# A change to a kernel

A Trainium2 kernel in Tile for eight cores. Each change is traced through the code before it is run; then its result is given, and at the end why.

## The inputs

From the reference program:

~~~python
kernel_name = 'mk_adj_resnorm_d2_adj_r2_97d3ad'
~~~

The reference program's inputs, by name, type and shape, before any split over the cores:

~~~text
x: bfloat16 [4096, 128]
adj: bfloat16 [4096, 4096]
L0_gnn_W_proj: bfloat16 [128, 128]
L0_gnn_b_proj: bfloat16 [128]
L0_gnn_W_gcn: bfloat16 [128, 128]
L0_gnn_b_gcn: bfloat16 [128]
L1_gnn_node_weight: bfloat16 [256, 128]
L1_gnn_node_bias: bfloat16 [128]
L1_gnn_edge_weight: bfloat16 [128, 128]
L1_gnn_edge_bias: bfloat16 [128]
~~~

## The kernel

This version passes the check below.

~~~python
import concourse.bass as bass
from concourse import mybir
from concourse.masks import make_identity
BF = mybir.dt.bfloat16
F32 = mybir.dt.float32
ALU = mybir.AluOpType
ACTF = mybir.ActivationFunctionType
ENG = mybir.EngineType
GROUPS = [list(range(8))]
EPS = 1e-5
TOP = 350
LIMIT = 350.0
def input_shard_spec():
    return {
        "adj": (("core_a", "core_b", "hbm"), None),
        "x": (("core_a", "core_b", "hbm"), None),
    }
def kernel(tc, ins, outs):
    nc = tc.nc
    adj, x, out = ins["adj"], ins["x"], outs[0]
    with (
        tc.sbuf_pool(name="big", bufs=1) as big,
        tc.sbuf_pool(name="const", bufs=1) as const,
        tc.sbuf_pool(name="work", bufs=2) as work,
        tc.psum_pool(name="pw", bufs=2) as pw,
    ):
        row = lambda v: v.rearrange("(a o) -> a o", a=1)
        at = [big.tile([128, 32, 256], BF, name=f"at{h}") for h in range(2)]
        pmt = [big.tile([128, 32 * 256 + 16 * h], BF, name=f"pm{h}") for h in range(2)]
        pm = [t[:, 0:8192].rearrange("p (k i) -> p k i", i=256) for t in pmt]
        nm = [big.tile([128, 32, 256], BF, name=f"nm{h}") for h in range(2)]
        nats = {0: big.tile([128, 4096], BF, name="nat0"), 1: big.tile([128, 4096], BF, name="nat1")}
        nats[2] = nats[0]
        xT = const.tile([128, 512], BF, name="xT")
        h2T = const.tile([128, 512], BF, name="h2T")
        Gm = const.tile([128, 4, 128], BF, name="Gm")
        G = big.tile([128, 8, 4, 128], BF, name="G")
        S = [big.tile([128, 32, 128], BF, name=f"S{q}") for q in range(2)] * 2
        wp = const.tile([128, 128], BF, name="wp")
        wg = const.tile([128, 128], BF, name="wg")
        bp = const.tile([128, 1], BF, name="bp")
        wr = const.tile([128, 3, 128], BF, name="wr")
        wl = const.tile([128, 3, 128], BF, name="wl")
        wd = const.tile([128, 5, 128], BF, name="wd")
        bg = const.tile([128, 128], BF, name="bg")
        bne = const.tile([128, 128], BF, name="bne")
        bnc = const.tile([128, 128], BF, name="bnc")
        diag = const.tile([128, 512], BF, name="diag")
        ones = const.tile([128, 128], BF, name="ones")
        ident = const.tile([128, 128], BF, name="ident")
        sel = const.tile([128, 2, 2, 128], BF, name="sel")
        xo = const.tile([128, 4, 128], BF, name="xo")
        mhalf = const.tile([128, 4], F32, name="mhalf")
        epst = const.tile([128, 1], F32, name="epst")
        warm = const.tile([128, 1], F32, name="warm")
        x1 = [const.tile([128, 128], BF, name=f"x1{q}") for q in range(4)]
        xp = [const.tile([128, 128], BF, name=f"xp{q}") for q in range(4)]
        every = [const.tile([128, 8, 128], BF, name=f"every{q}") for q in range(4)]
        def load_t(q):
            nc.sync.dma_start_transpose(
                out=at[q // 2][:, :, (q % 2) * 128:(q % 2 + 1) * 128],
                in_=adj[q * 128:(q + 1) * 128, :])
        def load_n(q, g):
            nc.sync.dma_start(out=nats[q][:, g * 1024:(g + 1) * 1024], in_=adj[q * 128:(q + 1) * 128, g * 1024:(g + 1) * 1024])
        def ln_a(src):
            st = work.tile([128, 6], F32, name="st")
            mv = work.tile([128, 2], F32, name="mv", bufs=4)
            ve = work.tile([128, 1], F32, name="ve")
            rs = work.tile([128, 1], F32, name="rs", bufs=4)
            nc.vector.bn_stats(st[:], src)
            nc.vector.bn_aggr(mv[:], st[:])
            nc.vector.tensor_scalar(ve[:], mv[:, 1:2], EPS, None, ALU.add)
            nc.gpsimd.tensor_tensor(rs[:], ve[:], mhalf[:, 0:1], ALU.pow)
            return mv, rs
        def u_piece(q, g):
            h, o = q // 2, (q % 2) * 128
            src = at[h][:, g * 8:g * 8 + 8, o:o + 128]
            r = work.tile([128, 8, 128], BF, name="r", bufs=2)
            u = work.tile([128, 8, 128], BF, name="u", bufs=4)
            nc.vector.tensor_scalar(r[:], src, 0.0, None, ALU.max)
            nc.vector.tensor_tensor(u[:], r[:], src, ALU.mult)
            nc.scalar.activation(S[q][:, g * 8:g * 8 + 8, :], u[:], ACTF.Tanh)
        l0 = {}
        def l0_mm(q, g):
            if g == 0:
                l0[q] = pw.tile([128, 512], F32, name="ps")
                nc.tensor.matmul(l0[q][:, :128], ones[:], bg[:], start=True, stop=False)
            for k in range(g * 8, g * 8 + 8):
                nc.tensor.matmul(l0[q][:, :128], S[q][:, k, :], G[:, k // 4, k % 4, :], start=False, stop=(k == 31))
        def l0_ln_a(q):
            ps = l0[q]
            y = work.tile([128, 128], F32, name="y", bufs=4)
            nc.vector.scalar_tensor_tensor(y[:], ps[:, :128], 0.0, xo[:, q, :], ALU.max, ALU.add)
            mv, rs = ln_a(y[:])
            return q, y, mv, rs
        def l0_ln_b(a):
            q, y, mv, rs = a
            nc.vector.tensor_scalar(xp[q][:, 1:128], y[:, 1:128], mv[:, 0:1], rs[:], ALU.subtract, ALU.mult)
            return lambda: nc.gpsimd.tensor_scalar(x1[q][:], y[:], mv[:, 0:1], rs[:], ALU.subtract, ALU.mult)
        def mask(eng, m, h, e):
            dst = (None, pm, nm)[m]
            v = lambda a: a[:].rearrange("p (r e) i -> p e r i", e=4)[:, e]
            if eng is nc.scalar:
                nc.scalar.activation(v(dst[h]), v(at[h]), ACTF.Sign)
            else:
                nc.vector.tensor_scalar(v(dst[h]), v(at[h]), 0.0, None, (ALU.is_gt, ALU.is_lt)[m - 1])
        def exchange(dst, src, pat):
            with tc.collective(replica_groups=GROUPS, shared_outs=[dst], sems=1) as cc:
                n = cc.remote_dma_broadcast_einops(dst, src, remote_sem=cc.sems[0], repeat=pat)
                cc.wait_inc(cc.sems[0], n, acquire=[dst])
        def evac(eng, dst, src):
            if eng is nc.scalar:
                nc.scalar.copy(dst, src)
            else:
                nc.vector.tensor_copy(dst, src)
        with tc.manual_schedule(engines={ENG.PE, ENG.DVE, ENG.Activation, ENG.SP}):
            with tc.psum_pool(name="pa", bufs=1, reuse_waits="tile") as pa:
                acc = [[pa.tile([128, 256], F32, name=f"acc{m}0")] for m in range(3)]
                mats = [at, pm, nm]
                def l1_mm(e, m, h, last=3):
                    for r in range(8):
                        nc.tensor.matmul(acc[m][h][:], every[e][:, r, :], mats[m][h][:, r * 4 + e, :],
                                         start=(e == 0 and r == 0), stop=(e == last and r == 7))
                nc.vector.memset(ones[:], 1.0)
                nc.vector.memset(epst[:], EPS)
                nc.sync.dma_start(out=xo[:], in_=x[:, :].rearrange("(t p) f -> p t f", p=128))
                nc.scalar.dma_start(out=wp[:], in_=ins["L0_gnn_W_proj"][:, :])
                nc.sync.dma_start(out=wg[:], in_=ins["L0_gnn_W_gcn"][:, :])
                make_identity(nc, ident[:])
                nc.gpsimd.dma_start(out=bp[:], in_=ins["L0_gnn_b_proj"].rearrange("(p a) -> p a", a=1))
                for g in range(4):
                    load_n(0, g)
                load_n(1, 0)
                nc.scalar.activation(warm[:], epst[:], ACTF.Tanh)
                nc.vector.memset(bg[:], 0.0)
                nc.vector.memset(mhalf[:], -0.5)
                for q in range(4):
                    nc.vector.memset(xp[q][:], 1.0)
                nc.vector.memset(bne[:], 0.0)
                nc.vector.memset(sel[:], 0.0)
                nc.gpsimd.dma_start(out=bg[0:1, :], in_=row(ins["L0_gnn_b_gcn"]))
                with tc.psum_pool(name="pe", bufs=1, reuse_waits="tile") as pe:
                    tps = {}
                    def tr(q, g):
                        tp = pe.tile([128, 8, 128], BF, name="tp", bufs=3)
                        for k in range(8):
                            kk = g * 8 + k
                            nc.tensor.transpose(tp[:, k, :], nats[q][:, kk * 128:(kk + 1) * 128], ident[:])
                        tps[q, g] = tp
                    def ev(eng, q, g):
                        o = (q % 2) * 128
                        evac(eng, at[q // 2][:, g * 8:(g + 1) * 8, o:o + 128], tps[q, g][:])
                    V, A = nc.vector, nc.scalar
                    def keep_warm(n):
                        for g in range(n):
                            nc.tensor.matmul(acc[2][0][:, 0:128], ones[:], ones[:], start=True, stop=True)
                    keep_warm(21)
                    tp = pe.tile([128, 8, 128], BF, name="tp", bufs=3)
                    for t in range(4):
                        nc.tensor.transpose(tp[:, t, :], xo[:, t, :], ident[:])
                    nc.vector.tensor_copy(xT[:], tp[:, 0:4, :].rearrange("p a b -> p (a b)"))
                    ps = pw.tile([128, 512], F32, name="ps")
                    nc.tensor.matmul(ps[:], wp[:], xT[:], start=True, stop=True)
                    nc.scalar.activation(h2T[:], ps[:], ACTF.Tanh, bias=bp[:])
                    tr(0, 0)
                    ev(V, 0, 0)
                    ps = pw.tile([128, 512], F32, name="ps")
                    for t in range(4):
                        nc.tensor.matmul(ps[:, t * 128:(t + 1) * 128], h2T[:, t * 128:(t + 1) * 128], wg[:], start=True, stop=True)
                    nc.scalar.copy(Gm[:].rearrange("p a b -> p (a b)"), ps[:])
                    exchange(G[:], Gm[:], "R p t o -> S p R t o")
                    tr(0, 1)
                    ev(A, 0, 1)
                    u_piece(0, 0)
                    nc.vector.memset(nats[1][:, 1024:1025], 0.0)
                    for g in (1, 2, 3):
                        load_n(1, g)
                    tr(0, 2)
                    tr(0, 3)
                    ev(V, 0, 2)
                    ev(A, 0, 3)
                    u_piece(0, 1)
                    u_piece(0, 2)
                    tr(1, 0)
                    u_piece(0, 3)
                    nc.vector.memset(nats[2][:, 0:1], 0.0)
                    for g in range(4):
                        load_n(2, g)
                    ev(V, 1, 0)
                    u_piece(1, 0)
                    keep_warm(10)
                    l0_mm(0, 0)
                    l0_mm(0, 1)
                    l0_mm(0, 2)
                    tr(1, 1)
                    l0_mm(0, 3)
                    ln0 = l0_ln_a(0)
                    ev(V, 1, 1)
                    tr(1, 2)
                    tr(1, 3)
                    fin0 = l0_ln_b(ln0)
                    ev(A, 1, 2)
                    ev(A, 1, 3)
                    u_piece(1, 1)
                    exchange(every[0][:], xp[0][:], "R p f -> S p R f")
                    load_t(3)
                    l0_mm(1, 0)
                    tr(2, 0)
                    tr(2, 1)
                    l1_mm(0, 0, 0)
                    l0_mm(1, 1)
                    tr(2, 2)
                    u_piece(1, 2)
                    u_piece(1, 3)
                    l0_mm(1, 2)
                    l0_mm(1, 3)
                    mask(V, 1, 0, 0)
                    mask(V, 2, 0, 0)
                    ev(V, 2, 0)
                    ev(A, 2, 1)
                    l1_mm(0, 1, 0)
                    tr(2, 3)
                    l1_mm(0, 2, 0)
                    ln1 = l0_ln_a(1)
                    ev(V, 2, 2)
                    ev(A, 2, 3)
                    mask(A, 2, 1, 0)
                    u_piece(2, 0)
                    mask(V, 1, 1, 0)
                    fin1 = l0_ln_b(ln1)
                    exchange(every[1][:], xp[1][:], "R p f -> S p R f")
                    nc.vector.memset(wr[:, 0, 0:1], 0.0)
                    nc.vector.memset(diag[:], 0.0)
                    u_piece(2, 1)
                with tc.psum_pool(name="pb", bufs=1, reuse_waits="tile") as pb:
                    for m in range(3):
                        acc[m].append(pb.tile([128, 256], F32, name=f"acc{m}1"))
                    for m in range(3):
                        l1_mm(0, m, 1)
                    mask(V, 1, 0, 1)
                    u_piece(2, 2)
                    u_piece(2, 3)
                    l1_mm(1, 0, 0)
                    l1_mm(1, 1, 0)
                    mask(V, 2, 0, 1)
                    for g in range(4):
                        l0_mm(2, g)
                    l1_mm(1, 2, 0)
                    mask(V, 1, 1, 1)
                    mask(A, 2, 1, 1)
                    for m in range(3):
                        l1_mm(1, m, 1)
                    u_piece(3, 0)
                    u_piece(3, 1)
                    ln2 = l0_ln_a(2)
                    u_piece(3, 2)
                    fin2 = l0_ln_b(ln2)
                    exchange(every[2][:], xp[2][:], "R p f -> S p R f")
                    u_piece(3, 3)
                    for g in range(4):
                        l0_mm(3, g)
                    mask(V, 1, 0, 2)
                    mask(V, 2, 0, 2)
                    mask(A, 2, 1, 2)
                    mask(V, 1, 0, 3)
                    ln3 = l0_ln_a(3)
                    mask(V, 2, 0, 3)
                    fin3 = l0_ln_b(ln3)
                    exchange(every[3][:], xp[3][:], "R p f -> S p R f")
                    for m in range(3):
                        l1_mm(2, m, 0)
                    l1_mm(2, 0, 1)
                    mask(A, 2, 1, 3)
                    fin0()
                    fin1()
                    fin2()
                    fin3()
                    pid = nc.gpsimd.partition_id()
                    nw, ew = ins["L1_gnn_node_weight"], ins["L1_gnn_edge_weight"]
                    nc.sync.dma_start(out=wr[:, 0, :], in_=ew[:, :])
                    nc.sync.dma_start(out=wr[:, 1:3, :], in_=nw.rearrange("(s p) o -> p s o", s=2))
                    nc.sync.dma_start(out=wl[:, 0, :], in_=ew[0:1, :].partition_broadcast(128))
                    for s in range(2):
                        nc.sync.dma_start(out=wl[:, 1 + s, :], in_=nw[s * 128:s * 128 + 1, :].partition_broadcast(128))
                    nc.sync.dma_start(out=bne[0:1, :], in_=row(ins["L1_gnn_node_bias"]))
                    nc.sync.dma_start(out=bne[1:2, :], in_=row(ins["L1_gnn_edge_bias"]))
                    flat = adj[:, :].flatten()
                    body = flat[bass.ds(pid * 512, 511 * 4097)].rearrange("(a b) -> a b", b=4097)[:, 0:1].rearrange("a b -> b a")
                    last = flat[bass.ds(pid * 512 + 511 * 4097, 1)].rearrange("(a b) -> a b", b=1)
                    with nc.allow_non_contiguous_dma(reason="diagonal"):
                        for r in range(2):
                            nc.gpsimd.dma_start(out=diag[r:r + 1, 0:511], in_=body)
                            nc.gpsimd.dma_start(out=diag[r:r + 1, 511:512], in_=last)
                    for s in range(2):
                        for t in range(2):
                            nc.vector.tensor_copy(sel[:, s, t, s * 64:(s + 1) * 64], ident[:].rearrange("p (c u) -> p u c", u=2)[:, t, :])
                    def center(dst, src, n):
                        nc.vector.tensor_reduce(wm[:, 0:n], src, op=ALU.add, axis=mybir.AxisListType.X)
                        for m in range(n):
                            nc.vector.scalar_tensor_tensor(dst[:, m, :], wm[:, m:m + 1].broadcast_to([128, 128]), -1.0 / 128, src[:, m, :], ALU.mult, ALU.add)
                    wm = const.tile([128, 4], F32, name="wm")
                    wf = const.tile([128, 4, 128], F32, name="wf")
                    nc.vector.tensor_tensor(wf[:, 0:3, :], wr[:], wl[:], ALU.subtract)
                    nc.vector.tensor_copy(wf[:, 3, :], bne[:])
                    center(wf, wf, 4)
                    nc.vector.tensor_copy(wd[:, 0:3, :], wf[:, 0:3, :])
                    nc.vector.tensor_tensor(wd[:, 3, :], wf[:, 1, :], wf[:, 2, :], ALU.add)
                    nc.vector.tensor_scalar(wd[:, 4, :], wf[:, 2, :], -1.0, None, ALU.mult)
                    nc.vector.tensor_copy(bnc[:], wf[:, 3, :])
                    mask(V, 1, 1, 2)
                    mask(V, 1, 1, 3)
                    allf = [const.tile([128, 8, 2, 128], BF, name=f"allf{h}") for h in range(2)]
                    nc.scalar.activation(warm[:], epst[:], ACTF.Sqrt)
                    xT3 = const.tile([128, 128], BF, name="xT3")
                    ym = const.tile([128, 128], BF, name="ym")
                    ya = const.tile([128, 8, 128], BF, name="ya")
                    flags = const.tile([1, 8, 2], BF, name="flags")
                    cnt = const.tile([1, 4], F32, name="cnt")
                    mine = const.tile([1, 2], BF, name="mine")
                    flag = const.tile([1, 1], mybir.dt.int32, name="flag")
                    ops, accs = {}, {}
                    with tc.collective(replica_groups=GROUPS, shared_outs=[a[:] for a in (*allf, flags, ya)], sems=3 + 4) as cc:
                        def bias(h, banks):
                            for t in range(2):
                                ops[h, t] = ps = banks[t][:, 0:128]
                                nc.tensor.matmul(ps, diag[:, h * 256:h * 256 + 256].rearrange("p (c u) -> p u c", u=2)[:, t, :], bnc[:], start=True, stop=False)
                                for s in range(2):
                                    nc.tensor.matmul(ps, sel[:, s, t, :], x1[h * 2 + s][:], start=False, stop=False)
                        def count(h):
                            nc.vector.tensor_reduce(cnt[:, h:h + 1], acc[1][h][0:1, :], op=ALU.max, axis=mybir.AxisListType.X)
                        def cp(eng, m, h):
                            if h not in accs:
                                accs[h] = work.tile([128, 3, 256], BF, name="accs")
                            evac(eng, accs[h][:, m, :], acc[m][h][:])
                        def proj(h, t, m, stop=None):
                            w = m if h == 0 or m == 0 else m + 2
                            nc.tensor.matmul(ops[h, t], accs[h][:, m, :].rearrange("p (c u) -> p u c", u=2)[:, t, :], wd[:, w, :], start=False, stop=(m == 2) if stop is None else stop)
                        def ln_out(cc, h, queues):
                            fin = work.tile([128, 2, 128], BF, name="fin")
                            sq = work.tile([128, 2, 128], BF, name="sq")
                            rs = work.tile([128, 2], F32, name="rs2")
                            for t in range(2):
                                nc.scalar.activation(sq[:, t, :], ops[h, t], ACTF.Square, accum_out=rs[:, t:t + 1])
                            nc.scalar.activation(rs[:], rs[:], ACTF.Sqrt, bias=epst[:], scale=1.0 / 128)
                            nc.vector.reciprocal(rs[:], rs[:])
                            nc.vector.tensor_scalar(fin[:, 0, :], ops[h, 0], rs[:, 0:1], None, ALU.mult)
                            nc.scalar.activation(fin[:, 1, :], ops[h, 1], ACTF.Copy, scale=rs[:, 1:2])
                            pieces = 1 if h == 0 else 4
                            n = 128 // pieces
                            for g in range(pieces):
                                sem, ps = cc.sems[h * (1 + g)], slice(g * n, g * n + n)
                                inc = cc.remote_dma_broadcast_einops(allf[h][ps], fin[ps], remote_sem=sem, repeat="R p t f -> S p R t f")
                                cc.wait_inc(sem, inc, acquire=[allf[h][ps]])
                            for g in range(pieces):
                                ps = slice(g * n, g * n + n)
                                queues[g % 2].dma_start(
                                    out=out[:, :].rearrange("(r h p t) f -> h p r (t f)", r=8, h=2, t=2)[h, ps],
                                    in_=allf[h][ps].rearrange("p r t f -> p r (t f)"))
                        ps = pw.tile([128, 1024], BF, name="ps")
                        nc.tensor.transpose(ps[:, 0:128], xp[3][:], ident[:])
                        nc.scalar.copy(xT3[:], ps[:, 0:128])
                        l1_mm(3, 1, 0)
                        l1_mm(3, 0, 0)
                        cp(A, 1, 0)
                        ps = pw.tile([128, 512], F32, name="ps")
                        nc.tensor.matmul(ps[:, 0:128], xT3[:], wd[:, 4, :], start=True, stop=True)
                        nc.scalar.copy(ym[:], ps[:, 0:128])
                        inc = cc.remote_dma_broadcast_einops(ya[:], ym[:], remote_sem=cc.sems[6], repeat="R p f -> S p R f")
                        cc.wait_inc(cc.sems[6], inc, acquire=[ya[:]])
                        l1_mm(3, 2, 0)
                        bias(0, [pw.tile([128, 512], F32, name="ps") for t in range(2)])
                        cp(V, 0, 0)
                        cp(V, 2, 0)
                        count(0)
                        l1_mm(2, 1, 1)
                        for t in range(2):
                            for m in (1, 0, 2):
                                proj(0, t, m)
                        ln_out(cc, 0, (nc.sync, nc.scalar))
                        l1_mm(2, 2, 1, 2)
                        cp(A, 2, 1)
                        l1_mm(3, 1, 1)
                        cp(A, 1, 1)
                        count(1)
                        nc.vector.tensor_scalar(mine[:], cnt[:, 0:2], LIMIT, None, ALU.is_gt)
                        inc = cc.remote_dma_broadcast_einops(flags[:], mine[:], remote_sem=cc.sems[5], repeat="R p f -> S p R f")
                        cc.wait_inc(cc.sems[5], inc, acquire=[flags[:]])
                        bias(1, [acc[0][0], acc[1][0]])
                        for t in range(2):
                            proj(1, t, 2, False)
                        l1_mm(3, 0, 1)
                        cp(V, 0, 1)
                        for t in range(2):
                            proj(1, t, 1, False)
                        def last(t, lo, hi):
                            for r in range(lo, hi):
                                nc.tensor.matmul(ops[1, t], mats[2][1][:, r * 4 + 3, :].rearrange("p (c u) -> p u c", u=2)[:, t, :], ya[:, r, :], start=False, stop=False)
                        last(0, 0, 8)
                        last(1, 0, 4)
                        proj(1, 0, 0, True)
                        last(1, 4, 8)
                        proj(1, 1, 0, True)
                        ln_out(cc, 1, (nc.sync, nc.scalar))
                        nc.vector.tensor_reduce(cnt[:, 2:3], flags[:].rearrange("p r f -> p (r f)"), op=ALU.max, axis=mybir.AxisListType.X)
                        nc.vector.tensor_copy(flag[:], cnt[:, 2:3])
                    over = nc.values_load(flag[0:1, 0:1], min_val=0, max_val=1)
                    with tc.If(over != 0):
                        filt, rem = pmt[0][:].bitcast(F32), pmt[1][:].bitcast(F32)
                        v8 = const.tile([128, 8], F32, name="v8")
                        nc.vector.memset(rem[:, 4096:4098], 2.0)
                        for q in range(4):
                            nc.gpsimd.dma_start(out=nats[0][:], in_=adj[q * 128:(q + 1) * 128, :])
                            nc.vector.tensor_scalar(rem[:, 0:4096], nats[0][:], 0.0, None, ALU.max)
                            nc.vector.tensor_tensor(rem[:, 0:4096], rem[:, 0:4096], nats[0][:], ALU.mult)
                            nc.scalar.activation(filt, rem[:, 0:4096], ACTF.Tanh)
                            nc.vector.tensor_copy(rem[:, 0:4096], filt)
                            nc.vector.memset(rem[:, 4096:4098], 2.0)
                            for i in range((TOP + 2) // 8):
                                nc.vector.max(v8[:], rem[:, 0:4098])
                                nc.vector.match_replace(rem[:, 0:4098], v8[:], rem[:, 0:4098], -1.0)
                            nc.vector.tensor_scalar(rem[:, 0:4096], rem[:, 0:4096], 0.0, None, ALU.max)
                            nc.vector.tensor_tensor(nats[1][:], filt, rem[:, 0:4096], ALU.subtract)
                            for g in range(4):
                                tp = pw.tile([128, 8, 128], BF, name="ps")
                                for k in range(8):
                                    kk = g * 8 + k
                                    nc.tensor.transpose(tp[:, k, :], nats[1][:, kk * 128:(kk + 1) * 128], ident[:])
                                nc.vector.tensor_copy(S[q][:, g * 8:(g + 1) * 8, :], tp[:])
                            for g in range(4):
                                l0_mm(q, g)
                            f = l0_ln_b(l0_ln_a(q))
                            f()
                            exchange(every[q][:], xp[q][:], "R p f -> S p R f")
                        for h in range(2):
                            for e in range(4):
                                mask(V, 1, h, e)
                        for h in range(2):
                            for m in range(3):
                                for e in range(4):
                                    l1_mm(e, m, h)
                        with tc.collective(replica_groups=GROUPS, shared_outs=[a[:] for a in allf], sems=1 + 4) as cc2:
                            for h in range(2):
                                accs[h] = work.tile([128, 3, 256], BF, name="accs")
                                for m in range(3):
                                    cp(V, m, h)
                                bias(h, [pw.tile([128, 512], F32, name="ps") for t in range(2)])
                                for t in range(2):
                                    for m in range(3):
                                        proj(h, t, m)
                                ln_out(cc2, h, (nc.gpsimd, nc.gpsimd))
~~~

## The check

Each version is built for the chip and then run in the instruction-level simulator with its race detector on. The run must end, and the outputs must be finite and agree with the reference within bounds. A version can fail by a data race, a semaphore race, a deadlock, NaN or inf, wrong values, a read of memory that it has not written, or a refusal by the build. The simulator fills memory that was never written with NaN and refuses most reads of bytes that still belong to an earlier tile. Tile gives a tile its slot at its first write; tiles of one tag take their slots in the order in which the code first writes them, while other ready work may be reordered; a deadlock over slots is found when the kernel is built.

## Change 1, to the kernel above

~~~diff
--- before.py
+++ after.py
@@ -81,12 +81,13 @@
             nc.vector.tensor_tensor(u[:], r[:], src, ALU.mult)
             nc.scalar.activation(S[q][:, g * 8:g * 8 + 8, :], u[:], ACTF.Tanh)
         l0 = {}
-        def l0_mm(q, g):
-            if g == 0:
+        def l0_mm(q, g, ts=(0, 1, 2, 3)):
+            if q not in l0:
                 l0[q] = pw.tile([128, 512], F32, name="ps")
                 nc.tensor.matmul(l0[q][:, :128], ones[:], bg[:], start=True, stop=False)
             for k in range(g * 8, g * 8 + 8):
-                nc.tensor.matmul(l0[q][:, :128], S[q][:, k, :], G[:, k // 4, k % 4, :], start=False, stop=(k == 31))
+                if k % 4 in ts:
+                    nc.tensor.matmul(l0[q][:, :128], S[q][:, k, :], G[:, k // 4, k % 4, :], start=False, stop=(k == 31))
         def l0_ln_a(q):
             ps = l0[q]
             y = work.tile([128, 128], F32, name="y", bufs=4)
@@ -112,14 +113,15 @@
             if eng is nc.scalar:
                 nc.scalar.copy(dst, src)
             else:
-                nc.vector.tensor_copy(dst, src)
-        with tc.manual_schedule(engines={ENG.PE, ENG.DVE, ENG.Activation, ENG.SP}):
+                eng.tensor_copy(dst, src)
+        with tc.manual_schedule(engines={ENG.PE, ENG.Pool, ENG.DVE, ENG.Activation, ENG.SP}):
             with tc.psum_pool(name="pa", bufs=1, reuse_waits="tile") as pa:
-                acc = [[pa.tile([128, 256], F32, name=f"acc{m}0")] for m in range(3)]
+                bank = [pa.tile([128, 512], F32, name=f"acc{m}0") for m in range(3)]
+                acc = [[b[:, 0:256]] for b in bank]
                 mats = [at, pm, nm]
                 def l1_mm(e, m, h, last=3):
                     for r in range(8):
-                        nc.tensor.matmul(acc[m][h][:], every[e][:, r, :], mats[m][h][:, r * 4 + e, :],
+                        nc.tensor.matmul(acc[m][h], every[e][:, r, :], mats[m][h][:, r * 4 + e, :],
                                          start=(e == 0 and r == 0), stop=(e == last and r == 7))
                 nc.vector.memset(ones[:], 1.0)
                 nc.vector.memset(epst[:], EPS)
@@ -141,8 +143,12 @@
                 nc.gpsimd.dma_start(out=bg[0:1, :], in_=row(ins["L0_gnn_b_gcn"]))
                 with tc.psum_pool(name="pe", bufs=1, reuse_waits="tile") as pe:
                     tps = {}
+                    spare = {(0, 3): 0, (1, 0): 1}
                     def tr(q, g):
-                        tp = pe.tile([128, 8, 128], BF, name="tp", bufs=3)
+                        if (q, g) in spare:
+                            tp = bank[spare[q, g]][:].bitcast(BF).rearrange("p (k i) -> p k i", i=128)
+                        else:
+                            tp = pe.tile([128, 8, 128], BF, name="tp", bufs=3)
                         for k in range(8):
                             kk = g * 8 + k
                             nc.tensor.transpose(tp[:, k, :], nats[q][:, kk * 128:(kk + 1) * 128], ident[:])
@@ -150,7 +156,20 @@
                     def ev(eng, q, g):
                         o = (q % 2) * 128
                         evac(eng, at[q // 2][:, g * 8:(g + 1) * 8, o:o + 128], tps[q, g][:])
-                    V, A = nc.vector, nc.scalar
+                    V, A, P = nc.vector, nc.scalar, nc.gpsimd
+                    def r_psum(eng, q, g):
+                        rr[q, g] = r = work.tile([128, 8, 128], BF, name="rp", bufs=2)
+                        if eng is nc.scalar:
+                            nc.scalar.activation(r[:], tps[q, g][:], ACTF.Relu)
+                        else:
+                            eng.tensor_scalar(r[:], tps[q, g][:], 0.0, None, ALU.max)
+                    def u_psum(q, g, eng=nc.vector):
+                        if (q, g) not in rr:
+                            r_psum(V, q, g)
+                        u = work.tile([128, 8, 128], BF, name="u", bufs=4)
+                        eng.tensor_tensor(u[:], rr[q, g][:], rr[q, g][:], ALU.mult)
+                        return lambda: nc.scalar.activation(S[q][:, g * 8:g * 8 + 8, :], u[:], ACTF.Tanh)
+                    rr = {}
                     def keep_warm(n):
                         for g in range(n):
                             nc.tensor.matmul(acc[2][0][:, 0:128], ones[:], ones[:], start=True, stop=True)
@@ -163,47 +182,52 @@
                     nc.tensor.matmul(ps[:], wp[:], xT[:], start=True, stop=True)
                     nc.scalar.activation(h2T[:], ps[:], ACTF.Tanh, bias=bp[:])
                     tr(0, 0)
-                    ev(V, 0, 0)
                     ps = pw.tile([128, 512], F32, name="ps")
                     for t in range(4):
                         nc.tensor.matmul(ps[:, t * 128:(t + 1) * 128], h2T[:, t * 128:(t + 1) * 128], wg[:], start=True, stop=True)
                     nc.scalar.copy(Gm[:].rearrange("p a b -> p (a b)"), ps[:])
-                    exchange(G[:], Gm[:], "R p t o -> S p R t o")
+                    for t in (0, 2):
+                        exchange(G[:, :, t:t + 2, :], Gm[:, t:t + 2, :], "R p t o -> S p R t o")
                     tr(0, 1)
-                    ev(A, 0, 1)
-                    u_piece(0, 0)
+                    tr(0, 2)
+                    tr(0, 3)
+                    u_psum(0, 0)()
+                    s01 = u_psum(0, 1, P)
+                    ev(A, 0, 0)
+                    u_psum(0, 2)()
+                    s01()
                     nc.vector.memset(nats[1][:, 1024:1025], 0.0)
                     for g in (1, 2, 3):
                         load_n(1, g)
-                    tr(0, 2)
-                    tr(0, 3)
-                    ev(V, 0, 2)
-                    ev(A, 0, 3)
-                    u_piece(0, 1)
-                    u_piece(0, 2)
+                    u_psum(0, 3)()
+                    nc.vector.memset(nats[2][:, 0:1], 0.0)
+                    for g in (0, 1):
+                        load_n(2, g)
+                    ev(V, 0, 3)
+                    ev(A, 0, 1)
                     tr(1, 0)
-                    u_piece(0, 3)
-                    nc.vector.memset(nats[2][:, 0:1], 0.0)
-                    for g in range(4):
-                        load_n(2, g)
-                    ev(V, 1, 0)
-                    u_piece(1, 0)
+                    u_psum(1, 0)()
                     keep_warm(10)
-                    l0_mm(0, 0)
-                    l0_mm(0, 1)
-                    l0_mm(0, 2)
-                    tr(1, 1)
+                    for ts in ((0, 1), (2, 3)):
+                        for g in range(3):
+                            l0_mm(0, g, ts)
                     l0_mm(0, 3)
                     ln0 = l0_ln_a(0)
-                    ev(V, 1, 1)
+                    tr(1, 1)
+                    ev(V, 0, 2)
                     tr(1, 2)
                     tr(1, 3)
                     fin0 = l0_ln_b(ln0)
+                    exchange(every[0][:], xp[0][:], "R p f -> S p R f")
+                    nc.vector.memset(nats[2][:, 2048:2049], 0.0)
+                    for g in (2, 3):
+                        load_n(2, g)
+                    load_t(3)
+                    ev(V, 1, 1)
+                    ev(A, 1, 0)
                     ev(A, 1, 2)
                     ev(A, 1, 3)
                     u_piece(1, 1)
-                    exchange(every[0][:], xp[0][:], "R p f -> S p R f")
-                    load_t(3)
                     l0_mm(1, 0)
                     tr(2, 0)
                     tr(2, 1)
@@ -234,7 +258,7 @@
                     u_piece(2, 1)
                 with tc.psum_pool(name="pb", bufs=1, reuse_waits="tile") as pb:
                     for m in range(3):
-                        acc[m].append(pb.tile([128, 256], F32, name=f"acc{m}1"))
+                        acc[m].append(pb.tile([128, 256], F32, name=f"acc{m}1")[:])
                     for m in range(3):
                         l1_mm(0, m, 1)
                     mask(V, 1, 0, 1)
@@ -331,7 +355,7 @@
                         def cp(eng, m, h):
                             if h not in accs:
                                 accs[h] = work.tile([128, 3, 256], BF, name="accs")
-                            evac(eng, accs[h][:, m, :], acc[m][h][:])
+                            evac(eng, accs[h][:, m, :], acc[m][h])
                         def proj(h, t, m, stop=None):
                             w = m if h == 0 or m == 0 else m + 2
                             nc.tensor.matmul(ops[h, t], accs[h][:, m, :].rearrange("p (c u) -> p u c", u=2)[:, t, :], wd[:, w, :], start=False, stop=(m == 2) if stop is None else stop)
~~~

### Trace

1. The diff in order.
   - `l0_mm` gains `ts`. Its test `if g == 0` becomes `if q not in l0`, which touches `l0` and tag `ps` of `pw` (bufs=2).
   - `evac` uses `eng.tensor_copy`.
   - `ENG.Pool` joins the manual schedule.
   - `acc` becomes views of `bank`, three full-bank PSUM tiles in `pa`.
   - `tr(0,3)` and `tr(1,0)` write `bank[0]` and `bank[1]` instead of tag `tp`.
   - `r_psum` and `u_psum` are new, with tag `rp` (bufs=2, 2048 B each); tag `u` is kept.
   - The G exchange splits into two halves of dim `t`.
   - The transposes, evacuations, loads and l0 matmuls are reordered.
   - `acc[m][1]` and `cp` use APs.

2. Shapes of the bank views. `[128, 512]` F32 is 2048 B, one bank. Bitcast to BF it is 1024 elements, which gives `p (k i)` with k=8, i=128. `acc[m][h]` is now an AP, and its uses `acc[1][h][0:1, :]`, `acc[2][0][:, 0:128]` and `banks[t][:, 0:128]` slice that AP. Banks held are pa 3 + pw 2 + pe 3 = 8, and `pb` follows `pe`, so the count is as before.

3. Can an l1 matmul overwrite a transpose still being read? `bank[0]` holds (0,3). It is read by `u_psum(0, 3)` and `ev(V, 0, 3)`, then written by `l1_mm(0, 0, 0)`, whose first matmul has `start=True`. `bank[1]` holds (1,0). It is read by `u_psum(1, 0)` and `ev(A, 1, 0)`, both before `l1_mm(0, 1, 0)`. These are accesses to one tile, so they are tracked. The start flag clears the bits over the bank, as the Trainium skill's PSUM page states. Closed.

4. Tag `tp`, three slots. xo takes slot 0, (0,0) slot 1, (0,1) slot 2, and (0,2) slot 0 once `xT` is copied. Next is (1,1), which needs (0,0) freed by `ev(A, 0, 0)`. Then (1,2) needs `ev(A, 0, 1)`, and (1,3) needs `ev(V, 0, 2)`. On DVE that evacuation follows `l0_ln_a(0)`, which needs the l0(0) matmuls; on PE these come before `tr(1, 1)`. There is no cycle. Later (2,0), (2,1) and (2,2) need `ev(V,1,1)`, `ev(A,1,2)` and `ev(A,1,3)`, none of which waits on a later PE instruction. Closed.

5. Tags `rp` and `u`, and Pool. `s01 = u_psum(0, 1, P)` makes r on DVE from PSUM, and Pool multiplies SBUF by SBUF into SBUF, so Pool touches no PSUM. `rp`: (0,0) slot 0, (0,1) slot 1, (0,2) slot 0 after the DVE multiply, and (0,3) whichever slot is free, after the DVE multiply of (0,2) or the Pool multiply of (0,1). Could Pool be stuck behind the G exchange? The sends need `Gm`, copied on ACT before any of these tanh instructions, so every core reaches its sends. `u`: the fifth tile (1,0) needs the tanh of (0,0), the first of these on ACT. relu(x)·relu(x) equals relu(x)·x, so the values hold. SBUF grows by 4096 B to roughly 193 KiB of the 208 usable. Closed.

6. Pool order. After `make_identity`, the sequence is `bp`, `bg`, the two G exchanges, the u(0,1) multiply, the pow of ln0, exchange 0, the pow of ln1, exchange 1, and so on to fin0–3, the diagonal DMAs and the last collective. Each entry's inputs come from earlier lines of the other engines, and all cores run the same order. Closed.

7. Split G exchange. Each half has destination `G[:, :, t:t + 2, :]` (8×2×128 per partition) and source 2×128, with its own collective and semaphore. t=0 and t=2 cover all four values of `t`. In the main path `l0_mm(0, g, ts)` runs k%4 in {0,1} and then {2,3} for g=0..2, and `l0_mm(0, 3)` runs all of g=3. That is 32 matmuls with k=31 last, so `stop` is on the last one. The bias goes in once. Closed.

8. Every caller of `l0_mm`. For q=0 the first call finds `l0` empty, allocates and adds the bias; the same holds for q=1, 2 and 3. The remaining caller is in the `tc.If` body:
   `for g in range(4): l0_mm(q, g)` inside `for q in range(4)`.
   Before the change, g=0 bound a new `ps` tile there and issued the bias matmul with `start=True`. Now `l0` already holds keys 0..3 from the main path, so `q not in l0` is false for all four. The 32 matmuls, with `start=False`, and then `l0_ln_a(q)` are traced against the main-path tiles. The body is traced at build whether or not `over` is set at run time. By contrast, `cp` has the same kind of test, but the fallback rebinds `accs[h] = work.tile(...)` first; no such line exists for `l0`.

9. What this does to tag `ps`. A tile's release depends on all of its accessors, and the last accessors of `l0[0]`..`l0[3]` are now in the `If` body at the end of the program. `pw` has bufs=2. Trip through the order: the early `ps` tiles (projection, `Gm`) are released by their ACT readers. `l0[0]` takes one slot at `l0_mm(0, 0, (0, 1))`, and `l0[1]` takes the other at `l0_mm(1, 0)`. Neither can now be released before the `If`. `l0_mm(2, 0)` then first writes `l0[2]` with its bias matmul and needs a third slot.

10. Could something let `l0[2]` through? PE is manually ordered, so that bias matmul comes before every fallback matmul. The fallback also depends on `over`, which comes from `flags`, `cnt` and the l1 work after it. The release of `l0[0]` waits for fallback matmuls queued behind the instruction that waits for the release. Only two slots exist under the tag, and the other is held by `l0[1]` in the same way. The cycle holds on every schedule. It is a slot wait within one core and needs no input value.

11. Were the slots somehow handed on, the fallback would accumulate without the bias and with stale bits or foreign bytes. That is a second fault of the same lines, met only if the branch ran. The slot cycle comes first, since slot assignment precedes any execution.

12. Weighing. The bank sharing, the Pool multiply, the split exchange and the reordering all close. The one fault is `if q not in l0`, which keeps four `ps` tiles live to the end of the program against two slots. The forecast is a deadlock over slots, found when the kernel is built, at the first write of `l0[2]`.

Verdict before the run: it deadlocks (chance of passing: 5 in 100).

### Result

The version deadlocked.

~~~text
concourse.bass_interp.DeadlockException: Deadlock detected!
Tile ps_606 (needed by I-607, InstMatmult from kernel.py::87) is waiting for a slot of tag 'ps' (without tag= or offset=, a tile's tag is its name) of pool 'pw' (bufs=2); all of that tag's slots are held by ps_318, ps_408.
If the tiles on a line above must be live at the same time, raise bufs= for their tag or give some of them another tag.
Core 0, ins I-608, InstMatmult from kernel.py::90 deadlocked waiting for instruction I-607, InstMatmult from kernel.py::87 to start in instruction I-608
Core 0, ins I-609, InstMatmult from kernel.py::90 deadlocked waiting for instruction I-608, InstMatmult from kernel.py::90 to start in instruction I-609
Core 0, ins I-610, InstMatmult from kernel.py::90 deadlocked waiting for instruction I-609, InstMatmult from kernel.py::90 to start in instruction I-610
~~~

## Trying a fix

Steps 8 to 10 found it: ps_606 is the tile of `l0[2]`, I-607 its bias matmul at kernel.py::87, and ps_318 and ps_408 are `l0[0]` and `l0[1]`, kept live in `pw` (bufs=2). Each pass over a q must bind a fresh tile once, in the fallback too.

~~~diff
--- before.py
+++ after.py
@@ -83,5 +83,5 @@
         l0 = {}
         def l0_mm(q, g, ts=(0, 1, 2, 3)):
-            if q not in l0:
+            if g == 0 and 0 in ts:
                 l0[q] = pw.tile([128, 512], F32, name="ps")
                 nc.tensor.matmul(l0[q][:, :128], ones[:], bg[:], start=True, stop=False)
~~~

The new test is true once per pass: at `l0_mm(0, 0, (0, 1))`, at every default call with g=0, and again in the fallback, but not for (2, 3). Each main-path tile then ends at its `l0_ln_a`, so two slots suffice and the fallback regains its bias. The remaining risk is a second fault hidden by the build failure: Pool's manual order, the split G exchange or the shared banks. The traced orders close, so a pass is likely. Chance of passing: 85 in 100.

The patched version passed the check.

The pass confirms that one fresh tile per pass over a q removes the slot wait, with Pool's manual order kept; the patched version was not run on a chip. The patch cures the fault and gives up no overlap and no part of the change. The result does not show whether the `tc.If` body ran, so its regained bias rests on the code. By the code, clearing all four old entries of `l0` before the fallback loop would also do; that was not run.

## Why change 1 failed

The rule that decides the case is Tile's: a tile's release depends on all of its accessors, those traced inside a `tc.If` body included, whatever the value of `over` at run time. Before the change, `if g == 0:` in `l0_mm` protected these lines. It bound a new tile on every pass over a q, the fallback's passes included, so each main-path tile had its last access at its own `l0_ln_a`.

On a chip. The build stops while the instructions are being ordered, so no program exists and nothing reaches a chip.

The trace in hindsight. The forecast was right, and steps 8 to 10 decided it. Step 6 (Pool's manual order) and steps 3 and 7 (the shared banks and the split G exchange) stand unchanged in the patched version, which passed the check. The second fault, in step 11 (a fallback without its bias matmul), goes with the same edit: by the code, the fallback's g=0 call again makes a tile and issues the `start=True` bias matmul. The runs do not show whether that branch was taken.

To carry over. When an allocation guard changes from a loop index to "key not yet in a dict", list every later caller, conditional arms included: a caller that finds an old key keeps that tile live to that point, so count the live tiles against the tag's `bufs`.
